# A change to a kernel

A Trainium2 kernel in raw Bass. Each change is traced through the code before it is run; then its result is given, and at the end why.

## The inputs

From the reference program:

~~~python
kernel_name = 'mk_decoder_preln_d4_seqx_r8_b6c9bd'
~~~

The reference program's inputs, by name, type and shape:

~~~text
x: float32 [16, 64, 256]
ctx_512: float32 [16, 64, 64]
L0_attn_Wq: float32 [192, 256]
L0_attn_Wk: float32 [192, 256]
L0_attn_Wv: float32 [384, 256]
L0_attn_Wb: float32 [6, 256]
L0_attn_Wa: float32 [6, 256]
L0_attn_A_log: float32 [6]
L0_attn_dt_bias: float32 [6]
L0_attn_conv_wq: float32 [192, 4]
L0_attn_conv_wk: float32 [192, 4]
L0_attn_conv_wv: float32 [384, 4]
L0_attn_Wg: float32 [384, 256]
L0_attn_norm_w: float32 [64]
L0_attn_Wo: float32 [256, 384]
L0_ffn_gate_w: float32 [256, 8]
L0_ffn_fc1_w: float32 [8, 256, 256]
L0_ffn_fc1_b: float32 [8, 256]
L0_ffn_fc2_w: float32 [8, 256, 256]
L0_ffn_fc2_b: float32 [8, 256]
L0_ffn_alpha: float32 [8]
L1_attn_Wa: float32 [64, 256]
L1_attn_ba: float32 [64]
L1_attn_Wb: float32 [64, 256]
L1_attn_bb: float32 [64]
L1_attn_Wout: float32 [256, 64]
L1_attn_bout: float32 [256]
L1_xattn_Wq: float32 [2048, 256]
L1_xattn_w_kc_q: float32 [16, 128, 192]
L1_xattn_w_kc_kv: float32 [16, 128, 64]
L1_xattn_W_qr: float32 [16, 192, 64]
L1_xattn_W_kr: float32 [16, 64, 64]
L1_xattn_Wo: float32 [256, 2048]
L1_ffn_Wg: float32 [8, 256, 256]
L1_ffn_Wu: float32 [8, 256, 256]
L1_ffn_Wd: float32 [8, 256, 256]
L1_ffn_Ga: float32 [2, 256, 64]
L1_ffn_Gb: float32 [2, 64, 256]
L1_ffn_Ua: float32 [2, 256, 64]
L1_ffn_Ub: float32 [2, 64, 256]
L1_ffn_Da: float32 [2, 256, 64]
L1_ffn_Db: float32 [2, 64, 256]
L1_ffn_Wr: float32 [256, 8]
L1_ffn_temperature: float32 [1]
L2_attn_Wq: float32 [16, 256, 16]
L2_attn_bq: float32 [16, 16]
L2_attn_Wk: float32 [16, 256, 16]
L2_attn_bk: float32 [16, 16]
L2_attn_Wv: float32 [16, 256, 16]
L2_attn_bv: float32 [16, 16]
L2_attn_Wo: float32 [256, 256]
L2_attn_bo: float32 [256]
L2_xattn_Wq: float32 [2048, 256]
L2_xattn_w_kc_q: float32 [16, 128, 192]
L2_xattn_w_kc_kv: float32 [16, 128, 64]
L2_xattn_W_qr: float32 [16, 192, 64]
L2_xattn_W_kr: float32 [16, 64, 64]
L2_xattn_Wo: float32 [256, 2048]
L2_ffn_weight: float32 [256, 256]
L2_ffn_scale: float32 [256]
L2_ffn_expert_masks: float32 [32, 256, 256]
L2_ffn_router_w: float32 [32, 256]
L3_attn_Wq_a: float32 [256, 192]
L3_attn_q_norm_w: float32 [192]
L3_attn_Wq_b: float32 [192, 3072]
L3_attn_Wk_rope: float32 [256, 64]
L3_attn_Wkv_a: float32 [256, 64]
L3_attn_kv_norm_w: float32 [64]
L3_attn_Wkv_b: float32 [64, 4096]
L3_attn_Wo: float32 [2048, 256]
L3_ffn_A: float32 [8, 64, 256]
L3_ffn_Bw: float32 [8, 256, 64]
L3_ffn_Wg: float32 [8, 256]
~~~

## The kernel

This version passes the check below. Parts that the changes do not touch are left out, as marked.

~~~python
from contextlib import ExitStack, contextmanager
import concourse.bass as bass
from concourse import mybir
P = 128
BATCH, SEQ, D = 16, 64, 256
TOK = BATCH * SEQ
NT = TOK // P
KC = D // P
BANK = 512
EPS_LN = 1e-5
ALU = mybir.AluOpType
ACT = mybir.ActivationFunctionType
# ... lines 13 to 19 left out
STAGES = list(range(11))
# ... lines 21 to 42 left out
class Kit:
    @contextmanager
    def stage(self, *names):
# ... lines 46 to 50 left out
        self.former = list(named.values())
# ... lines 52 to 65 left out
def bc(ap, dim, n):
    lst = [list(p) for p in ap.ap]
# ... lines 68 to 93 left out
    nc, x, h, hT, ps = k.nc, k.x, k.h, k.hT, k.ps
# ... lines 95 to 192 left out
def row_on_all(ap, n=P):
    return bass.AP(tensor=ap.tensor, offset=ap.offset, ap=[[0, n]] + [list(p) for p in ap.ap])
# ... lines 195 to 211 left out
    nc, ps, x = k.nc, k.ps, k.x
# ... lines 213 to 439 left out
    nc, ps, x = k.nc, k.ps, k.x
# ... lines 441 to 608 left out
    nc, ps = k.nc, k.ps
# ... lines 610 to 694 left out
def stage_L1_both(k, w):
    nc, ps = k.nc, k.ps
# ... lines 697 to 709 left out
    with k.stage("proj", "tanh", "cut", "scan", "out", "hb", "xh", "xs", "vzero", "vals", "c1", "c1s", "c2", "c2s", "nf", "nfs",
# ... lines 711 to 802 left out
        def _(act):
# ... lines 804 to 819 left out
            for g, dst in enumerate((a, b)):
# ... lines 821 to 922 left out
def stage_L2_xattn(k, w):
    nc, ps = k.nc, k.ps
# ... lines 925 to 939 left out
    swapped = bass.AP(tensor=swapped.tensor, offset=swapped.offset + BANK,
                      ap=[list(swapped.ap[0]), [-BANK, 2]] + [list(e) for e in swapped.ap[2:]])
# ... lines 942 to 1025 left out
    nc, ps = k.nc, k.ps
# ... lines 1027 to 1186 left out
        attend(k, block, s, t, lambda h: (0, P), lambda h: qb[:, h % 3, :],
               {"pe": lambda pe, h: pe_q(pe, 2 * h), "pe_b": lambda pe, h: pe_q(pe, 2 * h + 1),
                "act": lambda act, h: act_q(act, 2 * h), "act_b": lambda act, h: act_q(act, 2 * h + 1),
                "dve": lambda dve, h: dve_q(dve, 2 * h), "dve_b": lambda dve, h: dve_q(dve, 2 * h + 1), "ready": lambda h: 2 * h + 2}, 192 ** -0.5, causal=k.causal, turned=False)
class First:
    def __init__(self, room, E):
        self.mx, self.eq, self.mr = room.take(NT), room.take(NT, E), room.take(NT)
def pick_first(k, chain, vals, f, sel, picked=None):
    nc = k.nc
    E = vals.shape[-1]
    chain.step(nc.vector.tensor_reduce(f.mx, vals, AX.X, ALU.max))
    chain.step(nc.vector.tensor_tensor(f.eq, vals, bc(f.mx, 2, E), ALU.is_equal))
    chain.step(nc.vector.tensor_tensor(f.eq, f.eq, bc(k.rev[:, 0:E], 1, NT), ALU.mult))
    chain.step(nc.vector.tensor_reduce(f.mr, f.eq, AX.X, ALU.max))
    if picked is None:
        chain.step(nc.vector.tensor_tensor(sel, f.eq, bc(f.mr, 2, E), ALU.is_equal))
    else:
        nc.vector.tensor_tensor(sel, f.eq, bc(f.mr, 2, E), ALU.is_equal).then_inc(picked, 1)
def softmax_rows(k, dve, chain, s, logits, pr, mx, sm):
    nc = k.nc
    E = pr.shape[-1]
    chain.step(nc.vector.tensor_reduce(mx, logits, AX.X, ALU.max))
    nc.vector.tensor_tensor(pr, logits, bc(mx, 2, E), ALU.subtract).then_inc(s["shifted"], 1)
    dve.wait_ge(s["exps"], 1)
    chain.step(nc.vector.tensor_reduce(sm, pr, AX.X, ALU.add))
    chain.step(nc.vector.reciprocal(sm, sm))
    chain.step(nc.vector.tensor_tensor(pr, pr, bc(sm, 2, E), ALU.mult))
def route_logits(k, pe, w_router, E, bank, sem):
    for j in range(NT):
        for c in range(KC):
            last = k.nc.tensor.matmul(k.ps[:, bank, j * E:(j + 1) * E], k.hT[:, c, j * P:(j + 1) * P],
                                      w_router[:, c, :], start=c == 0, stop=c == KC - 1)
    last.then_inc(sem, 1)
def load_L0_ffn(k, w, sem):
    d, eng, r = k.dram, k.nc.sync, w.region
    w.fc1, w.fc2 = r.take(8, KC, D), r.take(8, KC, D)
    w.gate, w.b1, w.b2, w.alpha = r.take(KC, 8), r.take(2, 8), r.take(D, rows=8), r.take(8)
    p = "L0_ffn_"
    eng.dma_start(w.gate, d[p + "gate_w"].rearrange("(c p) e -> p c e", p=P)).then_inc(sem, 16)
    eng.dma_start(w.b1, d[p + "fc1_b"]).then_inc(sem, 16)
    eng.dma_start(w.b2, d[p + "fc2_b"]).then_inc(sem, 16)
    eng.dma_start(w.alpha, row_on_all(d[p + "alpha"])).then_inc(sem, 16)
    for e in range(8):
        eng.dma_start(w.fc1[:, e], d[p + "fc1_w"][e].rearrange("(c p) i -> p c i", p=P)).then_inc(sem, 16)
        eng.dma_start(w.fc2[:, e], d[p + "fc2_w"][e].rearrange("(c p) i -> p c i", p=P)).then_inc(sem, 16)
    return 16 * 20
def stage_L0_ffn(k, w):
    nc, ps, x, E = k.nc, k.ps, k.x, 8
    k.work.clear()
    r = k.work
    pr, sel, sel2, rest, comb = (r.take(NT, E) for _ in range(5))
    f = First(r, E)
    mx, sm = r.take(NT), r.take(NT)
    act1 = r.take(2, KC, TOK)
    combT = r.take(TOK, rows=E)
    h_top, h_rest = k.rounded.take(KC, TOK, dt=F32R), k.rounded.take(KC, TOK, dt=F32R)
    w_top, w_rest = k.rounded.take(2, KC, P, dt=F32R), k.rounded.take(2, KC, P, dt=F32R)
    half_weights = lambda q: w.fc1[:, q // 2, :, (q % 2) * P:(q % 2 + 1) * P]
    with k.stage("h_top", "h_rest", "w_top", "w_rest", "logits", "shifted", "exps", "chain", "comb", "combT", "cT", "h1", "gelu", "y", "acc", "bias", "biased",
                 *NORM_SEMS) as (block, s):
        def accumulate_bank(i):
            return ps[:, 4 + i, :].rearrange("p (a d) -> p a d", a=2)
        @block.tensor
        def _(pe):
            pe.wait_ge(w.sem, w.loaded)
            route_logits(k, pe, w.gate, E, 7, s["logits"])
            for e in range(E + 1):
                if e < E:
                    for m in range(2):
                        q = 2 * e + m
                        pe.wait_ge(s["w_rest"], q + 1)
                        if e == 0:
                            pe.wait_ge(s["h_rest"], KC)
                        for half in range(2):
                            n = 4 * e + 2 * m + half
                            if e:
                                pe.wait_ge(s["gelu"], n - 3)
                            for c in range(KC):
                                for part, (a, b) in enumerate(((w_top, h_top), (w_top, h_rest), (w_rest, h_top))):
                                    last = nc.tensor.matmul(ps[:, 2 * m + half, :], a[:, q % 2, c, :],
# ... lines 1267 to 1273 stand in the diff
                    last.then_inc(s["combT"], 1)
                    pe.wait_ge(s["cT"], 1)
                    for i in range(4):
                        for jj in range(2):
                            j = 2 * i + jj
                            last = nc.tensor.matmul(ps[:, 4 + i, jj * D:(jj + 1) * D], combT[:, j * P:(j + 1) * P], w.b2,
                                                    start=True, stop=True)
                        last.then_inc(s["bias"], 1)
                if e >= 1:
                    pe.wait_ge(s["gelu"], 4 * e)
                    for i in range(4):
                        if e >= 2:
                            pe.wait_ge(s["acc"], 8 * (e - 2) + 2 * i + 2)
                        else:
                            pe.wait_ge(s["biased"], i + 1)
                        for jj in range(2):
                            j = 2 * i + jj
                            for c in range(KC):
                                last = nc.tensor.matmul(ps[:, 4 + i, jj * D:(jj + 1) * D], act1[:, (e - 1) % 2, c, j * P:(j + 1) * P],
                                                        w.fc2[:, e - 1, c, :], start=c == 0, stop=c == KC - 1)
                        last.then_inc(s["y"], 1)
            for i in range(NT // 2):
                norm_turn(k, s, pe, i, (0, 1))
        @block.gpsimd
        def _(pool):
            for q in range(2 * E):
                pool.wait_ge(s["w_top"], q + 1)
                nc.gpsimd.tensor_tensor(w_rest[:, q % 2], half_weights(q), w_top[:, q % 2], ALU.subtract).then_inc(s["w_rest"], 1)
        def round_weights(act, q):
            nc.scalar.copy(w_top[:, q % 2], half_weights(q)).then_inc(s["w_top"], 1)
        @block.scalar
        def _(act):
            for c in range(KC):
                nc.scalar.copy(h_top[:, c, :], k.hT[:, c, :]).then_inc(s["h_top"], 1)
            act.wait_ge(w.sem, w.loaded)
            round_weights(act, 0)
            round_weights(act, 1)
            act.wait_ge(s["shifted"], 1)
            nc.scalar.activation(pr, pr, ACT.Exp).then_inc(s["exps"], 1)
            for e in range(E):
                if e >= 2:
                    act.wait_ge(s["y"], 4 * (e - 1))
                for m in range(2):
                    for half in range(2):
                        act.wait_ge(s["h1"], 4 * e + 2 * m + half + 1)
                        nc.scalar.activation(act1[:, e % 2, m, half * BANK:(half + 1) * BANK], ps[:, 2 * m + half, :], ACT.Gelu,
                                             bias=w.b1[:, m, e:e + 1]).then_inc(s["gelu"], 1)
                    if e + 1 < E:
                        round_weights(act, 2 * e + m + 2)
            norm_scalar_part(k, s, act, (0, 1))
        @block.vector
        def _(dve):
            chain = Chain(dve, s["chain"])
            for c in range(KC):
                dve.wait_ge(s["h_top"], c + 1)
                nc.vector.tensor_tensor(h_rest[:, c, :], k.hT[:, c, :], h_top[:, c, :], ALU.subtract).then_inc(s["h_rest"], 1)
            dve.wait_ge(w.sem, w.loaded)
            dve.wait_ge(s["logits"], 1)
            softmax_rows(k, dve, chain, s, ps[:, 7, 0:NT * E].rearrange("p (j e) -> p j e", e=E), pr, mx, sm)
            pick_first(k, chain, pr, f, sel)
            chain.step(nc.vector.scalar_tensor_tensor(rest, sel, -2.0, pr, ALU.mult, ALU.add))
            pick_first(k, chain, rest, f, sel2)
            chain.step(nc.vector.tensor_tensor(sel, sel, sel2, ALU.add))
            chain.step(nc.vector.tensor_tensor(pr, pr, sel, ALU.mult))
            chain.step(nc.vector.tensor_reduce(sm, pr, AX.X, ALU.add))
            chain.step(nc.vector.reciprocal(sm, sm))
            chain.step(nc.vector.tensor_tensor(pr, pr, bc(sm, 2, E), ALU.mult))
            nc.vector.tensor_tensor(comb, pr, bc(w.alpha, 1, NT), ALU.mult).then_inc(s["comb"], 1)
            dve.wait_ge(s["combT"], 1)
            nc.vector.tensor_copy(combT, ps[0:E, 5:7, :].rearrange("p a b -> p (a b)")).then_inc(s["cT"], 1)
            for i in range(4):
                dve.wait_ge(s["bias"], i + 1)
                nc.vector.tensor_tensor(x[:, 2 * i:2 * i + 2, :], x[:, 2 * i:2 * i + 2, :], accumulate_bank(i), ALU.add).then_inc(s["biased"], 1)
            dve.wait_ge(s["biased"], 4)
            for e in range(E):
                for j in range(NT):
                    if j % 2 == 0:
                        dve.wait_ge(s["y"], 4 * e + j // 2 + 1)
                    if e:
                        dve.wait_ge(s["acc"], 8 * (e - 1) + j + 1)
                    nc.vector.scalar_tensor_tensor(x[:, j, :], accumulate_bank(j // 2)[:, j % 2, :], comb[:, j, e:e + 1], x[:, j, :],
                                                   ALU.mult, ALU.add).then_inc(s["acc"], 1)
                    if e == E - 1 and j % 2:
                        dve.wait_ge(s["acc"], 8 * e + j + 1)
                        norm_front(k, s, dve, j // 2)
                        if j > 1:
                            norm_back(k, s, dve, j // 2 - 1)
            norm_back(k, s, dve, NT // 2 - 1)
def load_L1_ffn(k, w, sem):
    d, eng, r = k.dram, k.nc.sync, w.region
    w.g, w.u, w.d = r.take(8, KC, D), r.take(8, KC, D), r.take(8, KC, D)
    w.low = [(r.take(2, D, rows=64), r.take(2, D, rows=64)) for _ in range(3)]
    w.router, w.temp = r.take(KC, 8), r.take(1)
    p = "L1_ffn_"
    eng.dma_start(w.router, d[p + "Wr"].rearrange("(c p) e -> p c e", p=P)).then_inc(sem, 16)
    eng.dma_start(w.temp, row_on_all(d[p + "temperature"])).then_inc(sem, 16)
    for (a, b), n in zip(w.low, "GUD"):
        eng.dma_start(a, d[p + n + "aT"].rearrange("e r d -> r e d")).then_inc(sem, 16)
        eng.dma_start(b, d[p + n + "b"].rearrange("e r d -> r e d")).then_inc(sem, 16)
    for e in range(8):
        for t, n in ((w.g, "Wg"), (w.u, "Wu"), (w.d, "Wd")):
            eng.dma_start(t[:, e], d[p + n][e].rearrange("(c p) i -> p c i", p=P)).then_inc(sem, 16)
    return 16 * (8 + 24)
def stage_L1_ffn(k, w):
    import math
    nc, ps, x, E = k.nc, k.ps, k.x, 8
    CENTER, LOWER, UPPER = 1.0 / math.e, 0.5 - math.log(4.0 / 3.0), 0.5
    k.work.clear()
    r = k.work
    z, dist, fb, sel, sel2, zone, wt = (r.take(NT, E) for _ in range(7))
    f = First(r, E)
    sm, sm2, ne = r.take(NT), r.take(NT), r.take(NT)
    mid = r.take(2, KC, TOK)
# ... lines 1387 to 1393 stand in the diff
            return [(t, e, c, ab) for t, ab in zip((w.g, w.u, w.d), w.low) for e in range(2) for c in range(KC)]
        @block.tensor
# ... lines 1396 to 1406 stand in the diff
                    for m in range(2):
                        q = 2 * e + m
                        pe.wait_ge(s["w_rest"], 2 * q + 2)
                        for half in range(2):
                            n = 4 * e + 2 * m + half
                            if n >= 2:
                                pe.wait_ge(s["mid"], n - 1)
                            for i in range(2):
                                for c in range(KC):
                                    for part, (a, b) in enumerate(((w_top, h_top), (w_top, h_rest), (w_rest, h_top))):
                                        last = nc.tensor.matmul(ps[:, 2 * (n % 2) + i, :], a[:, q % 2, i, c, :],
# ... lines 1418 to 1423 stand in the diff
                        if e >= 2:
                            pe.wait_ge(s["acc"], 8 * (e - 2) + 2 * i + 2)
                        for jj in range(2):
# ... lines 1427 to 1433 stand in the diff
        @block.gpsimd
        def _(pool):
            for q in range(2 * E):
                pool.wait_ge(s["w_top"], 2 * q + 2)
# ... lines 1438 to 1443 stand in the diff
        def _(act):
# ... lines 1445 to 1451 stand in the diff
            act.wait_ge(s["dist"], 1)
            nc.scalar.activation(wt, dist, ACT.Exp, scale=-1.0 / 0.1).then_inc(s["expd"], 1)
            nc.scalar.activation(fb, dist, ACT.Exp, scale=-1.0 / 0.3).then_inc(s["expd"], 1)
            for n in range(4 * E):
                act.wait_ge(s["gu"], n + 1)
                if n >= 2:
                    act.wait_ge(s["mid"], n - 1)
                nc.scalar.activation(sil[:, n % 2, :], ps[:, 2 * (n % 2), :], ACT.Silu).then_inc(s["silu"], 1)
                if n % 2 == 0 and n // 2 + 1 < 2 * E:
                    round_weights(act, n // 2 + 1)
            norm_scalar_part(k, s, act, (0, 1))
        @block.vector
        def _(dve):
            chain = Chain(dve, s["chain"])
            for c in range(KC):
                dve.wait_ge(s["h_top"], c + 1)
                nc.vector.tensor_tensor(h_rest[:, c, :], k.hT[:, c, :], h_top[:, c, :], ALU.subtract).then_inc(s["h_rest"], 1)
            dve.wait_ge(w.sem, w.loaded)
# ... lines 1470 to 1479 stand in the diff
            chain.step(nc.vector.tensor_scalar(dist, z, CENTER, None, ALU.subtract))
            nc.vector.scalar_tensor_tensor(dist, dist, -1.0, dist, ALU.mult, ALU.max).then_inc(s["dist"], 1)
            dve.wait_ge(s["expd"], 2)
            chain.step(nc.vector.tensor_tensor(wt, wt, zone, ALU.mult))
            chain.step(nc.vector.tensor_reduce(sm, wt, AX.X, ALU.add))
            chain.step(nc.vector.tensor_scalar(ne, sm, 1e-8, None, ALU.is_lt))
            pick_first(k, chain, fb, f, sel)
            chain.step(nc.vector.scalar_tensor_tensor(zone, sel, -2.0, fb, ALU.mult, ALU.add))
            pick_first(k, chain, zone, f, sel2)
            chain.step(nc.vector.tensor_tensor(sel, sel, sel2, ALU.add))
            chain.step(nc.vector.tensor_tensor(fb, fb, sel, ALU.mult))
            chain.step(nc.vector.tensor_reduce(sm2, fb, AX.X, ALU.add))
            chain.step(nc.vector.tensor_scalar(sm2, sm2, 1e-8, None, ALU.max))
            chain.step(nc.vector.reciprocal(sm2, sm2))
            chain.step(nc.vector.tensor_tensor(sm2, sm2, ne, ALU.mult))
            chain.step(nc.vector.tensor_tensor(fb, fb, bc(sm2, 2, E), ALU.mult))
            chain.step(nc.vector.tensor_scalar(ne, ne, -1.0, 1.0, ALU.mult, ALU.add))
            chain.step(nc.vector.tensor_tensor(wt, wt, bc(ne, 2, E), ALU.mult))
            chain.step(nc.vector.tensor_tensor(wt, wt, fb, ALU.add))
            chain.step(nc.vector.tensor_reduce(sm, wt, AX.X, ALU.add))
            chain.step(nc.vector.tensor_scalar(sm, sm, 1e-8, None, ALU.max))
            chain.step(nc.vector.reciprocal(sm, sm))
            chain.step(nc.vector.tensor_tensor(wt, wt, bc(sm, 2, E), ALU.mult))
            def products(e):
                for i in range(4):
                    n = 4 * e + i
                    dve.wait_ge(s["silu"], n + 1)
                    if i == 0 and e >= 2:
                        dve.wait_ge(s["y"], 4 * (e - 1))
                    nc.vector.tensor_tensor(mid[:, e % 2, i // 2, (i % 2) * BANK:(i % 2 + 1) * BANK], sil[:, n % 2, :],
                                            ps[:, 2 * (n % 2) + 1, :], ALU.mult).then_inc(s["mid"], 1)
            def accumulate(e):
                for j in range(NT):
                    if j % 2 == 0:
# ... lines 1514 to 1520 stand in the diff
                        norm_front(k, s, dve, j // 2)
                        if j > 1:
# ... lines 1523 to 1529 stand in the diff
def load_L2_ffn(k, w, sem):
    d, eng, r = k.dram, k.nc.sync, w.region
    w.mask = r.take(32, KC, D)
    w.wT, w.router, w.scale = k.fixed.take(KC, D), k.fixed.take(KC, 32), k.fixed.take(D)
    p = "L2_ffn_"
    eng.dma_start(w.wT, d[p + "weightT"].rearrange("(c p) o -> p c o", p=P)).then_inc(sem, 16)
    eng.dma_start(w.router, d[p + "routerT"].rearrange("(c p) e -> p c e", p=P)).then_inc(sem, 16)
    eng.dma_start(w.scale, row_on_all(d[p + "scale"])).then_inc(sem, 16)
    for e in range(32):
        eng.dma_start(w.mask[:, e], d[p + "masksT"][e].rearrange("(c p) o -> p c o", p=P)).then_inc(sem, 16)
    return 16 * 35
BLOCKS = (TOK - 32) // P + 32
def stage_L2_ffn(k, w):
    nc, ps, x, h, E = k.nc, k.ps, k.x, k.h, 32
    MAGIC = 1.5 * 2 ** 23
    GROUP, LOADS, STORES, TURNED, WEIGHTS = 3, 4, 3, 3, 4
    groups = BLOCKS // GROUP
    assert groups * GROUP == BLOCKS
    k.work.clear()
    r = k.work
    pr, sel = r.take(NT, E), r.take(NT, E, dt=BF16)
    f = First(r, E)
    mx, sm = r.take(NT), r.take(NT)
    before, every = r.take(P, dt=BF16), r.take(P, dt=BF16)
    step, number = r.take(NT), r.take(BLOCKS)
    above, place = r.take(E, NT), r.take(NT, E)
    count, nblk, ends, base, one = (r.take(E) for _ in range(5))
    spot = r.take(NT, dt=U32)
    past, passed = r.take(BLOCKS, E), r.take(BLOCKS)
    table = r.take(BLOCKS, dt=I32)
    slots, sortedT = r.take(LOADS, GROUP, D), r.take(TURNED, KC, P)
    ys, weight = r.take(STORES, GROUP, D), r.take(WEIGHTS, KC, D)
    back = slots.rearrange("p a n d -> p (a n) d")[:, 0:NT, :]
    flat = w.mask.rearrange("p e c o -> p (e c o)")
    by_group = lambda t: t.rearrange("(g n p) d -> g p n d", n=GROUP, p=P)
    sorted_in, sorted_out = by_group(k.sorted_in), by_group(k.sorted_out)
    with k.stage("logits", "shifted", "exps", "chain", "ternary", "masked", "order", "sel", "ranks", "spots", "table",
                 "sent", "slots0", "slots1", "slots2", "slots3", "sorted", "sortedT", "y", "ys", "kept0", "kept1", "kept2",
                 *(f"back{j}" for j in range(NT)), "added", *NORM_SEMS) as (block, s):
        loaded = lambda g: (s[f"slots{g % LOADS}"], 16 * (g // LOADS + 1))
        kept = lambda g: (s[f"kept{g % STORES}"], 16 * (g // STORES + 1))
        @block.tensor
        def _(pe):
            def turn(b):
                g, n = divmod(b, GROUP)
                if n == 0:
                    pe.wait_ge(*loaded(g))
                if b >= 4:
                    pe.wait_ge(s["sortedT"], b - 3)
                for c in range(KC):
                    last = nc.tensor.transpose(ps[:, b % 4, c * P:(c + 1) * P], slots[:, g % LOADS, n, c * P:(c + 1) * P], k.ident)
                last.then_inc(s["sorted"], 1)
            def apply(b):
                pe.wait_ge(s["sortedT"], b + 1)
                pe.wait_ge(s["masked"], b + 1)
                if b >= 4:
                    pe.wait_ge(s["ys"], b - 3)
                for c in range(KC):
                    last = nc.tensor.matmul(ps[:, 4 + b % 4, 0:D], sortedT[:, b % TURNED, c, :], weight[:, b % WEIGHTS, c, :],
                                            start=c == 0, stop=c == KC - 1)
                last.then_inc(s["y"], 1)
            pe.wait_ge(w.sem, w.loaded)
            route_logits(k, pe, w.router, E, 7, s["logits"])
            pe.wait_ge(s["order"], 3)
            pe.wait_ge(s["sel"], 1)
            nc.tensor.matmul(ps[:, 5, 0:NT * E], every, sel.rearrange("p j e -> p (j e)"), start=True, stop=True)
            nc.tensor.matmul(ps[:, 6, 0:NT * E], before, sel.rearrange("p j e -> p (j e)"), start=True, stop=False)
            for j in range(NT - 1):
                last = nc.tensor.matmul(ps[:, 6, (j + 1) * E:NT * E].rearrange("p (j e) -> p j e", e=E), every,
                                        bc(sel[:, j, :], 1, NT - 1 - j), start=False, stop=j == NT - 2)
            last.then_inc(s["ranks"], 1)
            turn(0)
            turn(1)
            for b in range(BLOCKS):
                if b + 2 < BLOCKS:
                    turn(b + 2)
                apply(b)
            for i in range(NT // 2):
                norm_turn(k, s, pe, i, (0, 1))
        @block.scalar
# ... lines 1610 to 1721 left out
def stage_L3_ffn(k, w):
    nc, ps, x, E, R = k.nc, k.ps, k.x, 8, 64
# ... lines 1724 to 1729 left out
    low, lowT = r.take(2, BANK), r.take(2, BANK)
    with k.stage("logits", "shifted", "exps", "chain", "low", "kept", "turned", "copied", "y", "added") as (block, s):
        @block.tensor
        def _(pe):
            pe.wait_ge(w.sem, w.loaded)
            route_logits(k, pe, w.router, E, 7, s["logits"])
            for i in range(NT + 2):
                if i < NT:
# ... lines 1738 to 1741 left out
                    last.then_inc(s["low"], 1)
                if 1 <= i <= NT:
# ... lines 1744 to 1747 left out
                    for q in range(4):
                        last = nc.tensor.transpose(ps[:, 2 + j % 2, q * P:(q + 1) * P], low[:, j % 2, q * P:(q + 1) * P], k.ident)
# ... lines 1750 to 1768 left out
        def _(dve):
# ... lines 1770 to 1775 left out
            for j in range(NT + 2):
                if j < NT:
                    dve.wait_ge(s["low"], j + 1)
                    if j >= 2:
                        dve.wait_ge(s["turned"], j - 1)
                    nc.vector.tensor_tensor(low[:, j % 2, :].rearrange("p (e r) -> p e r", r=R),
# ... lines 1782 to 1797 left out
def stage_L2_attn(k, w):
    nc, ps, x = k.nc, k.ps, k.x
# ... lines 1800 to 1807 left out
    with k.stage("bk", "qk", "copied", "xb") as (block, s):
        @block.tensor
        def _(pe):
            pe.wait_ge(w.sem, w.loaded)
            for i, t in enumerate((w.q, w.k)):
# ... lines 1813 to 2008 left out
def stage_L0_attn(k, w):
    nc, ps, x = k.nc, k.ps, k.x
# ... lines 2011 to 2163 left out
    with k.stage(*names) as (block, s):
# ... lines 2165 to 2173 left out
        def _(pe):
            def decays(h):
# ... lines 2176 to 2178 left out
                for half, own in enumerate(halves):
# ... lines 2180 to 2182 left out
            def products(h, q, bank):
                n, rows = h // 3, slice(32 * (h % 3), 32 * (h % 3) + 32)
                for j in range(NT):
                    for half, own in enumerate(halves):
# ... lines 2187 to 2197 left out
            def turn(h):
                pe.wait_ge(s["R1"], h + 1)
                for j in range(NT):
                    for half, own in enumerate(halves):
# ... lines 2202 to 2204 left out
            def first(h, l):
# ... lines 2206 to 2211 left out
                for j in range(NT):
                    for half, own in enumerate(halves):
# ... lines 2214 to 2216 left out
            def second(h, l):
# ... lines 2218 to 2222 left out
                if l < 5:
                    for j in range(NT):
                        for half, own in enumerate(halves):
                            nc.tensor.matmul(ps[own, 3 * (h % 2) + 1, j * SEQ:(j + 1) * SEQ], Rm[h % 4][own, j, :],
                                             Wm[h % 2][own, j, :], start=True, stop=True, tile_position=(SEQ * half, SEQ * half))
                for j in range(NT):
                    for half, own in enumerate(halves):
# ... lines 2230 to 2232 left out
            def solve(h):
                pe.wait_ge(s["R"], nth(h, 5, 5))
                for j in range(NT):
                    for half, own in enumerate(halves):
# ... lines 2237 to 2240 left out
            def outputs(h):
                pe.wait_ge(s["Us"], h + 1)
                for j in range(NT):
                    for half, own in enumerate(halves):
# ... lines 2245 to 2487 left out
def decoder(nc, dram, out):
    with ExitStack() as ctx:
# ... lines 2490 to 2495 left out
        k.ps = ctx.enter_context(nc.psum_tensor("ps", [P, 8, BANK], F32))
# ... lines 2497 to 2519 left out
        for n, layer in enumerate(STAGES):
# ... lines 2521 to 2627 left out
~~~

## The check

Each version is built for the chip and then run in the instruction-level simulator with its race detector on. The run must end, and the outputs must be finite and agree with the reference within bounds. A version can fail by a data race, a semaphore race, a deadlock, NaN or inf, wrong values, a read of memory that it has not written, or a refusal by the build. The simulator fills memory that was never written with NaN and refuses most reads of bytes that still belong to an earlier tile. The race detector takes semaphore waits and drains, with what follows from them, as order. Queue order serves between TensorE's matmuls and transposes, except in the row-tile case below; on another engine it does not order a compute instruction's write after an earlier compute instruction's read, whatever the distance. It also counts as data races, when nothing orders them, two engines on one PSUM bank and 32-partition quadrant, reads included; two matmuls from different row tiles of one tiling mode into one bank and quadrant; and two Pool instructions in which different Q7 cores both read or both write the same 16 partitions, the cores being counted from each operand's start partition. A wait on an engine's compute instruction covers its earlier compute instructions. Most reads of SBUF or PSUM bytes last written under another tensor's name are refused, padding included.

## Change 1, to the kernel above

~~~diff
--- before.py
+++ after.py
@@ -1267,7 +1267,7 @@
                                                             b[:, c, half * BANK:(half + 1) * BANK],
                                                             start=c == 0 and part == 0, stop=c == KC - 1 and part == 2)
                             last.then_inc(s["h1"], 1)
-                if e == 0:
+                if e == 1:
                     pe.wait_ge(s["comb"], 1)
                     for j in range(NT):
                         last = nc.tensor.transpose(ps[0:E, 5 + j // 4, (j % 4) * P:(j % 4 + 1) * P], comb[:, j, :], k.ident)
@@ -1387,7 +1387,8 @@
     sil = r.take(2, BANK)
     h_top, h_rest = k.rounded.take(KC, TOK, dt=F32R), k.rounded.take(KC, TOK, dt=F32R)
     w_top, w_rest = k.rounded.take(2, 2, KC, P, dt=F32R), k.rounded.take(2, 2, KC, P, dt=F32R)
-    half_weights = lambda q: [t[:, q // 2, :, (q % 2) * P:(q % 2 + 1) * P] for t in (w.g, w.u)]
+    TURN = (2, 3, 4, 5, 6, 7, 0, 1)
+    half_weights = lambda q: [t[:, TURN[q // 2], :, (q % 2) * P:(q % 2 + 1) * P] for t in (w.g, w.u)]
     with k.stage("h_top", "h_rest", "w_top", "w_rest", "low", "lowed", "logits", "z", "sig", "dist", "expd", "chain", "gu", "silu", "mid", "y", "acc",
                  *NORM_SEMS) as (block, s):
         def low_targets():
@@ -1396,11 +1397,12 @@
         def _(pe):
             pe.wait_ge(w.sem, w.loaded)
             route_logits(k, pe, w.router, E, 7, s["logits"])
-            for n, (_, e, c, (a, b)) in enumerate(low_targets()):
-                last = nc.tensor.matmul(ps[:, n // 2, (n % 2) * D:(n % 2 + 1) * D], a[:, e, c * P:(c + 1) * P], b[:, e, :],
-                                        start=True, stop=True)
-            last.then_inc(s["low"], 1)
-            pe.wait_ge(s["lowed"], 6)
+            def low_rank(part):
+                for n, (_, e, c, (a, b)) in list(enumerate(low_targets()))[6 * part:6 * part + 6]:
+                    last = nc.tensor.matmul(ps[:, 4 + n // 2 % 3, (n % 2) * D:(n % 2 + 1) * D], a[:, e, c * P:(c + 1) * P], b[:, e, :],
+                                            start=True, stop=True)
+                last.then_inc(s["low"], 1)
+            low_rank(0)
             pe.wait_ge(s["h_rest"], KC)
             for e in range(E + 1):
                 if e < E:
@@ -1418,6 +1420,11 @@
                                                                 b[:, c, half * BANK:(half + 1) * BANK],
                                                                 start=c == 0 and part == 0, stop=c == KC - 1 and part == 2)
                             last.then_inc(s["gu"], 1)
+                if e == 0:
+                    pe.wait_ge(s["lowed"], 3)
+                    low_rank(1)
+                if e == 1:
+                    pe.wait_ge(s["lowed"], 6)
                 if e >= 1:
                     pe.wait_ge(s["mid"], 4 * e)
                     for i in range(4):
@@ -1427,7 +1434,7 @@
                             j = 2 * i + jj
                             for c in range(KC):
                                 last = nc.tensor.matmul(ps[:, 4 + i, jj * D:(jj + 1) * D], mid[:, (e - 1) % 2, c, j * P:(j + 1) * P],
-                                                        w.d[:, e - 1, c, :], start=c == 0, stop=c == KC - 1)
+                                                        w.d[:, TURN[e - 1], c, :], start=c == 0, stop=c == KC - 1)
                         last.then_inc(s["y"], 1)
             for i in range(NT // 2):
                 norm_turn(k, s, pe, i, (0, 1))
@@ -1438,6 +1445,8 @@
                 for i, t in enumerate(half_weights(q)):
                     nc.gpsimd.tensor_tensor(w_rest[:, q % 2, i], t, w_top[:, q % 2, i], ALU.subtract).then_inc(s["w_rest"], 1)
         def round_weights(act, q):
+            if q == 12:
+                act.wait_ge(s["lowed"], 6)
             for i, t in enumerate(half_weights(q)):
                 nc.scalar.copy(w_top[:, q % 2, i], t).then_inc(s["w_top"], 1)
         @block.scalar
@@ -1445,7 +1454,6 @@
             for c in range(KC):
                 nc.scalar.copy(h_top[:, c, :], k.hT[:, c, :]).then_inc(s["h_top"], 1)
             act.wait_ge(w.sem, w.loaded)
-            act.wait_ge(s["lowed"], 6)
             round_weights(act, 0)
             act.wait_ge(s["z"], 1)
             nc.scalar.activation(z, z, ACT.Sigmoid).then_inc(s["sig"], 1)
@@ -1470,10 +1478,13 @@
             dve.wait_ge(s["logits"], 1)
             chain.step(nc.vector.reciprocal(w.temp, w.temp))
             nc.vector.tensor_scalar(z, ps[:, 7, 0:NT * E].rearrange("p (j e) -> p j e", e=E), w.temp, None, ALU.mult).then_inc(s["z"], 1)
-            dve.wait_ge(s["low"], 1)
-            for n in range(0, 12, 2):
-                t, e = low_targets()[n][0:2]
-                nc.vector.tensor_tensor(t[:, e], t[:, e], ps[:, n // 2, :].rearrange("p (c d) -> p c d", c=2), ALU.add).then_inc(s["lowed"], 1)
+            def add_low(part):
+                dve.wait_ge(s["low"], part + 1)
+                for n in range(6 * part, 6 * part + 6, 2):
+                    t, e = low_targets()[n][0:2]
+                    nc.vector.tensor_tensor(t[:, e], t[:, e], ps[:, 4 + n // 2 % 3, :].rearrange("p (c d) -> p c d", c=2),
+                                            ALU.add).then_inc(s["lowed"], 1)
+            add_low(0)
             dve.wait_ge(s["sig"], 1)
             chain.step(nc.vector.tensor_scalar(zone, z, LOWER, None, ALU.is_ge))
             chain.step(nc.vector.scalar_tensor_tensor(zone, z, UPPER, zone, ALU.is_le, ALU.mult))
@@ -1514,7 +1525,7 @@
                         dve.wait_ge(s["y"], 4 * e + j // 2 + 1)
                     if e:
                         dve.wait_ge(s["acc"], 8 * (e - 1) + j + 1)
-                    nc.vector.scalar_tensor_tensor(x[:, j, :], ps[:, 4 + j // 2, (j % 2) * D:(j % 2 + 1) * D], wt[:, j, e:e + 1], x[:, j, :],
+                    nc.vector.scalar_tensor_tensor(x[:, j, :], ps[:, 4 + j // 2, (j % 2) * D:(j % 2 + 1) * D], wt[:, j, TURN[e]:TURN[e] + 1], x[:, j, :],
                                                    ALU.mult, ALU.add).then_inc(s["acc"], 1)
                     if e == E - 1 and j % 2:
                         dve.wait_ge(s["acc"], 8 * e + j + 1)
@@ -1523,7 +1534,9 @@
                             norm_back(k, s, dve, j // 2 - 1)
             for e in range(E):
                 products(e)
-                if e:
+                if e == 0:
+                    add_low(1)
+                else:
                     accumulate(e - 1)
             accumulate(E - 1)
             norm_back(k, s, dve, NT // 2 - 1)
~~~

### Trace

1. The diff, hunk by hunk.
 - L0_ffn, tensor queue: the `comb` transposes and bias matmuls move from turn e = 0 to e = 1 (banks 5–6, then 4–7; `comb`, `combT`, `cT`, `bias`).
 - L1_ffn: `TURN = (2, 3, 4, 5, 6, 7, 0, 1)`; `half_weights` reads `TURN[q // 2]` of `w.g`, `w.u`.
 - L1 tensor: `low_rank(part)` issues six matmuls into `4 + n // 2 % 3`; `low_rank(0)` comes before the loop and the early wait on `lowed` 6 goes.
 - L1 tensor: at e = 0, wait `lowed` 3 and `low_rank(1)`; at e = 1, wait `lowed` 6.
 - L1 tensor: `w.d[:, TURN[e - 1]]`.
 - L1 scalar: `round_weights` waits `lowed` 6 only at q = 12; the wait before q = 0 goes.
 - L1 vector: `add_low(part)` in two parts, `add_low(1)` after `products(0)`; the `wt` column becomes `TURN[e]`.

2. L0: can the later block deadlock? At e = 1 the tensor queue first issues h1 groups n = 4..7, which need `gelu` 1..4 and `w_rest` 3 and 4. The scalar queue reaches these after `shifted` 1, which Vector raises once it has `logits`; that precedes everything moved. It then runs the gelus of e = 0 on `h1` 1..4, with `round_weights(2)` after m = 0 and `round_weights(3)` after m = 1. Pool follows `w_top` 3 and 4. Nothing in this path needs `combT` or `biased`. Vector meanwhile sets `comb` and waits for `combT`. The tensor queue arrives, transposes, waits `cT` 1 and issues the biases. The first scalar wait that depends on them is `y` 4 at e = 2, and the y matmuls of e = 1 follow directly. There is no cycle.

3. L0: are the banks safe? h1 keeps to banks 0–3. The logits in bank 7 are read by Vector in `softmax_rows`, before `comb`; `pe.wait_ge(s["comb"], 1)` precedes the bias write to bank 7. `combT` is copied out of banks 5–6 before `cT`, on which the bias matmuls wait. The block still stands before `if e >= 1:`, whose e = 1 branch waits `biased` i + 1 before y overwrites bank 4 + i. In h1, n = 4 overwrites bank 0 after `gelu` 1, and n = 7 overwrites bank 3 after `gelu` 4, as its own line requires.

4. L1: which targets lie in which part? `low_targets` gives (g,0,c0), (g,0,c1), (g,1,c0), (g,1,c1), (u,0,..), (u,1,..), (d,0,..), (d,1,..). Part 0, n = 0..5, has n // 2 = 0, 1, 2: banks 4, 5, 6 for g0, g1, u0. Part 1, n = 6..11, has n // 2 = 3, 4, 5: banks 4, 5, 6 for u1, d0, d1. `add_low` reads `4 + n // 2 % 3` at n = 0, 2, 4 and 6, 8, 10: the same banks and the same expert. Each bank has two start=True groups in disjoint 256-column halves, each complete in one matmul. The Trainium skill's PSUM page says such a flag clears bits, not data, so the first half keeps its values.

5. Does part 1 overwrite banks still being read? The tensor queue waits `lowed` 3 before `low_rank(1)`. Those three increments come from the three adds of part 0, all on Vector. The adds of part 1 wait `low` 2, which only the last matmul of part 1 raises, so `lowed` cannot pass 3 early. Then y at e = 1 writes banks 4–7: `lowed` 6 closes 4–6. Bank 7 (logits) is read by the `z` instruction, before `products(0)` on Vector; `pe.wait_ge(s["mid"], 4 * e)` with e = 1 covers it.

6. With the early `lowed` 6 wait gone, may gu writes collide in banks 0–3? The low-rank products no longer use banks 0–3. n = 0 writes banks 0–1 and n = 1 writes banks 2–3, while Vector reads banks 4–6 and 7. From n = 2 the wait on `mid` n − 1 is untouched. The low matmuls contract over 64 rows, all starting at partition 0, and share no bank with the neighbouring gu matmuls; into y's banks the order goes through `lowed`. No row-tile conflict appears.

7. Deadlock over turns. Vector: `z`, `add_low(0)` on `low` 1 (issued right after the logits), then `sig`, `dist`, `expd`, routing, `products(0)`. Tensor at e = 0: n = 2 needs `mid` 1 and n = 3 needs `mid` 2, both from `products(0)`, which rests on `silu` 1 and 2. Scalar rounds q = 0 without `lowed`, answers `z` and `dist`, then runs silu and `round_weights(1)` at n = 0. After gu 4 the tensor queue issues `low_rank(1)`; `lowed` 3 already follows from `add_low(0)`. Vector finishes `products(0)` on `silu` 4, then meets `low` 2. At e = 1, n = 4 and 5 need `mid` 3 and 4; n = 6 and 7 need `mid` 5 and 6 from `products(1)`, which come after `add_low(1)`, whose `low` 2 is earlier in the tensor queue. `lowed` 6 is then certain. Every wait has an earlier source.

8. Are low-rank weights read before they are added? Turns 0..5 are experts 2..7, whose bytes no add touches. Expert 0 is turn 6, q = 12 and 13; expert 1 is q = 14 and 15. `round_weights(12)` runs at n = 22 and waits `lowed` 6. q = 13..15 follow on the same queue. Pool reads the same weights after `w_top` 2q + 2, 26 at q = 12, which inherits that wait. `w.d` of experts 0 and 1 is read at e − 1 = 6 and 7 on the tensor queue, long after its `lowed` 6. For experts 2..7, Scalar, Pool and the tensor queue read slices disjoint from `t[:, 0]` and `t[:, 1]`, so removing scalar's early wait opens no race. `w.low` is only read, and `w.loaded` covers it.

9. Do the permutations agree? Turn 0 uses gate and up of expert 2, `w.d[:, 2]` and `wt[:, j, 2:3]`; turn 6 uses 0 in all three; turn 7 uses 1. `mid`, `sil`, `act` banks and `acc` counts still go by turn. The sum over experts only changes order. `norm_front` still belongs to turn E − 1, the last.

10. Does the new branch lose an accumulate? At e = 0 there was none; e = 1..7 calls `accumulate(0..6)`, and `accumulate(7)` follows. `y` waits 4e + j // 2 + 1 match 32 increments in all. `products(2)` waits `y` 4, which the tensor queue issues at e = 1 without an `acc` wait.

11. New operands: `add_low` has one PSUM input and one SBUF input, both fp32 and starting at partition 0, legal on Vector. No allocation grows. `last` is local in `low_rank`, and the function uses names defined above it.

12. Weighing: no fault was found. The riskiest access is the scalar and Pool read of expert 0's gate and up weights without the early barrier; `if q == 12: act.wait_ge(s["lowed"], 6)` closes it, and `pe.wait_ge(s["lowed"], 3)` closes the reuse of banks 4–6. The version is expected to pass.

Verdict before the run: it passes the check (chance of passing: 92 in 100).

### Result

The version passed the check. It also gave the right result on a Trainium2 chip.

## Why change 1 passed

A near version deadlocked:

~~~text
DeadlockException: Deadlock detected!
simulate(): machine quiescent with 64 timeline(s) still parked — deadlock:
  core 0 I-6499: parked on SemWait { wait: SyncWait { sync_type: semaphore, id: 134, ant_name: Some("mid_11"), wait_mode: sem_ge_imm, wait_value: Some(1), wait_reg: None }, receive_overhead_ns: 29 }
  core 0 I-6517: parked on DeviceAcq
~~~

From that version to this one:

~~~diff
--- before.py
+++ after.py
@@ -1512,5 +1512,4 @@
             chain.step(nc.vector.reciprocal(sm, sm))
             chain.step(nc.vector.tensor_tensor(wt, wt, bc(sm, 2, E), ALU.mult))
-            add_low(1)
             def products(e):
                 for i in range(4):
@@ -1536,5 +1535,7 @@
             for e in range(E):
                 products(e)
-                if e:
+                if e == 0:
+                    add_low(1)
+                else:
                     accumulate(e - 1)
             accumulate(E - 1)
~~~

The riskiest place is where Vector runs the second low-rank add. `add_low(1)` waits for `low` 2, and the tensor queue raises that only in `low_rank(1)`, after all four gate/up groups of e = 0. Groups n = 2 and n = 3 first do `pe.wait_ge(s["mid"], n - 1)`, that is `mid` 1 and 2, and only `products(0)` on Vector supplies those. So, with the tensor queue in this order, `add_low(1)` must come after the multiplications of `products(0)` that raise `mid` 1 and 2; the line `if e == 0:` / `add_low(1)` following `products(e)` does this.

The near version called `add_low(1)` before `products` was even defined. Vector would wait for `low` 2 while the tensor queue waited for `mid` 1. The message shows an instruction parked on `mid_11` with `wait_value: Some(1)`. This is likely the tensor wait at n = 2: Scalar's `mid` wait at n = 2 comes after its wait for `gu` 3, which had not been raised. The message does not print Vector's side by name.

The bytes are safe too. `pe.wait_ge(s["lowed"], 3)` protects banks 4 to 6 for reuse, `pe.wait_ge(s["lowed"], 6)` protects them from y, and `if q == 12:` holds back the rounding of expert 0. The rule comes from the code: each queue stops at its own wait until the increment it waits for arrives.

The trace in hindsight. The forecast was right. Step 7 decided it: it ran `products(0)` up to `mid` 4 before Vector meets `low` 2, which is exactly the order the near version lacked. Step 10 covers the new branch. Steps 6 and 11 rest partly on left-out lines: the start at partition 0 of the `rows=64` operands and of the others comes from `take`, whose body is not printed. The simulator pass settles the bank and weight orders of steps 3, 5, 6 and 8 for the checker, and the chip run gave the right result as well.

To carry over. When work on one engine is split and its second half is moved behind another engine's loop turn, check that the consumer's wait stands after every increment the producer needs to reach that point; here `add_low(1)` follows `products(0)`, which raises `mid` 1 and 2.
